# A change to a kernel

A Trainium2 kernel in Tile. Each change is traced through the code before it is run; then its result is given, and at the end why.

## The inputs

The reference program's inputs, by name, type and shape:

~~~text
L0_attn_u: float32 [8, 512, 256]
L0_attn_in_proj_w: float32 [1552, 256]
L0_attn_conv_w: float32 [1024, 1, 4]
L0_attn_conv_b: float32 [1024]
L0_attn_dt_bias: float32 [8]
L0_attn_A_log: float32 [8]
L0_attn_D: float32 [8]
L0_attn_fc_D_w: float32 [8, 512]
L0_attn_norm_w: float32 [512]
L0_attn_out_proj_w: float32 [256, 512]
L0_ffn_Wr: float32 [256, 8]
L0_ffn_br: float32 [8]
L0_ffn_W1: float32 [8, 256, 1024]
L0_ffn_b1: float32 [8, 1024]
L0_ffn_W2: float32 [8, 1024, 256]
L0_ffn_b2: float32 [8, 256]
L1_attn_Wq: float32 [256, 256]
L1_attn_Wk: float32 [256, 256]
L1_attn_Wv: float32 [256, 256]
L1_attn_Wo: float32 [256, 256]
L1_attn_W_down_kv: float32 [256, 64]
L1_attn_W_up_k: float32 [64, 256]
L1_attn_W_up_v: float32 [64, 256]
L1_ffn_router_w: float32 [8, 256]
L1_ffn_router_b: float32 [8]
L1_ffn_experts_inter: float32 [7, 256, 1024]
L1_ffn_experts_out: float32 [7, 1024, 256]
~~~

## The kernel

This version passes the check below. Parts that the changes do not touch are left out, as marked.

~~~python
from contextlib import ExitStack
import concourse.bass as bass
import concourse.tile as tile
from concourse import mybir
from concourse._compat import with_exitstack
from concourse.masks import make_identity
FP = mybir.dt.float32
I32 = mybir.dt.int32
AF = mybir.ActivationFunctionType
ALU = mybir.AluOpType
AX = mybir.AxisListType
PSUM = bass.MemoryType.PSUM
DRAM = bass.MemoryType.DRAM
P = 128
B, S, DM = 8, 512, 256
NT = B * S
NTILE = NT // P
TPB = S // P
KC = DM // P
EPS = 1e-5
DI, NH, HD, DS = 512, 8, 64, 128
HC = DI // P
NXBC = 8
NE, FF = 8, 1024
FC = FF // P
NBLK = (NT + NE * (P - 1)) // P
CAP = NT // NE
NE1 = NE - 1
NSLOT1 = NE1 * CAP
HALF = CAP // 2
AH, AD, DL = 16, 16, 64
VW = AH * (AD + 1) + 16
CLAMP = 10000.0
DECAY = 0.01 * 0.01
def bc(ap, axis, shape):
    return ap.unsqueeze(axis).to_broadcast(shape)
@with_exitstack
def tile_kernel(ctx: ExitStack, tc: tile.TileContext, t, out: bass.AP):
    nc = tc.nc
    V, A, G, T, Y = nc.vector, nc.scalar, nc.gpsimd, nc.tensor, nc.sync
    const = ctx.enter_context(tc.tile_pool(name="const", bufs=1))
    res = ctx.enter_context(tc.tile_pool(name="res", bufs=1))
    dram = ctx.enter_context(tc.tile_pool(name="dram", bufs=1, space=DRAM))
    def ctile(name, shape, dtype=FP, pool=None):
        return (pool or const).tile(shape, dtype, name=name, tag=name)
    def load(name, shape, pool=None):
        w = ctile("w_" + name, shape, pool=pool)
        Y.dma_start(out=w, in_=t[name])
        return w
    ident = ctile("ident", [P, P])
    make_identity(nc, ident)
    ones = ctile("ones", [P, P])
    G.memset(ones, 1.0)
    def triangle(name, op, cm, step):
        m = ctile(name, [P, P])
        G.affine_select(out=m, in_=ones, pattern=[[step, P]], compare_op=op, fill=0.0, base=0, channel_multiplier=cm)
        return m
# ... lines 58 to 62 left out
    G.iota(pidx, pattern=[[0, 1]], base=0, channel_multiplier=1, allow_small_or_imprecise_dtypes=True)
    iota_e = ctile("iota_e", [P, NE])
    G.iota(iota_e, pattern=[[1, NE]], base=-NE, channel_multiplier=0, allow_small_or_imprecise_dtypes=True)
    iota_t = ctile("iota_t", [P, NTILE])
    G.iota(iota_t, pattern=[[P, NTILE]], base=0, channel_multiplier=0, allow_small_or_imprecise_dtypes=True)
    iota_b = ctile("iota_b", [P, NBLK])
    G.iota(iota_b, pattern=[[1, NBLK]], base=0, channel_multiplier=0, allow_small_or_imprecise_dtypes=True)
    zero = ctile("zero", [P, DM])
    G.memset(zero, 0.0)
    x_sb = res.tile([P, NTILE, DM], FP, name="x_sb", tag="x_sb")
    xnT = res.tile([P, KC, NT], FP, name="xnT", tag="xnT")
    xd0 = dram.tile([NBLK * P, DM], FP, name="xd0", tag="xd0")
    yd0 = dram.tile([NBLK * P, DM], FP, name="yd0", tag="yd0")
    xd1 = dram.tile([NSLOT1, DM], FP, name="xd1", tag="xd1")
    yd1 = dram.tile([NSLOT1 + 1, DM], FP, name="yd1", tag="yd1")
    for b in range(B):
# ... lines 79 to 81 left out
        )
    def clear(dst, rows):
        n = rows // P
        A.dma_start(out=dst.rearrange("(p r) d -> p r d", p=P), in_=bc(zero, 1, [P, n, DM]))
    clear(xd0, NBLK * P)
    clear(xd1, NSLOT1)
    A.dma_start(out=yd1[NSLOT1 : NSLOT1 + 1, :], in_=zero[0:1, :])
    def norm_and_project(xn, w_proj, n_proj, proj, pool, psum):
        for b in range(B):
            mv = pool.tile([P, TPB, 2], FP, name="mv", tag="mv")
            for c in range(TPB):
                st = pool.tile([P, 6], FP, name="st", tag="st", bufs=4)
                V.bn_stats(st, x_sb[:, b * TPB + c, :])
                V.bn_aggr(mv[:, c, :], st)
            ve = pool.tile([P, TPB], FP, name="ve", tag="ve")
# ... lines 97 to 103 left out
            for k in range(KC):
                tp = psum.tile([P, S], FP, name="tp", tag="tp", bufs=3)
# ... lines 106 to 108 left out
            pp = psum.tile([P, TPB, n_proj], FP, name="pp", tag="pp", bufs=2)
# ... lines 110 to 116 left out
    def rsqrt(pool, v, shape):
        sq = pool.tile(shape, FP, name="rq_s", tag="rq_s")
        A.activation(sq, v, AF.Sqrt)
        r = pool.tile(shape, FP, name="rq_r", tag="rq_r")
        V.reciprocal(r, sq)
        h = pool.tile(shape, FP, name="rq_h", tag="rq_h")
        V.tensor_tensor(h, r, r, ALU.mult)
        V.tensor_tensor(h, h, v, ALU.mult)
        V.tensor_scalar(h, h, -0.5, 1.5, ALU.mult, ALU.add)
        V.tensor_tensor(r, r, h, ALU.mult)
        return r
    E3 = [P, NTILE, NE]
    def softmax_experts(pool, logits, bias):
        pr = pool.tile(E3, FP, name="pr", tag="pr")
        V.tensor_tensor(pr, logits, bc(bias, 1, E3), ALU.add)
        m = pool.tile([P, NTILE], FP, name="sm_m", tag="sm_m")
        V.tensor_reduce(m, pr, AX.X, ALU.max)
        V.tensor_tensor(pr, pr, bc(m, 2, E3), ALU.subtract)
        A.activation(pr, pr, AF.Exp)
        V.tensor_reduce(m, pr, AX.X, ALU.add)
        V.reciprocal(m, m)
        V.tensor_tensor(pr, pr, bc(m, 2, E3), ALU.mult)
        return pr
    def first_max(pool, pr, tag):
        m = pool.tile([P, NTILE], FP, name="fm_m" + tag, tag="fm_m" + tag)
        V.tensor_reduce(m, pr, AX.X, ALU.max)
        oh = pool.tile(E3, FP, name="fm_o" + tag, tag="fm_o" + tag)
        V.tensor_tensor(oh, pr, bc(m, 2, E3), ALU.is_equal)
        V.tensor_tensor(oh, oh, bc(iota_e, 1, E3), ALU.mult)
        i = pool.tile([P, NTILE], FP, name="fm_i" + tag, tag="fm_i" + tag)
        V.tensor_reduce(i, oh, AX.X, ALU.min)
        V.tensor_tensor(oh, bc(i, 2, E3), bc(iota_e, 1, E3), ALU.is_equal)
        return m, oh
    def ranks(pool, psum, mask):
        flat = mask.rearrange("p t e -> p (t e)")
        pre = psum.tile([P, NTILE * NE], FP, name="pre", tag="pp", bufs=2)
        T.matmul(pre, row_lt, flat, start=True, stop=True)
        tot = psum.tile([P, NTILE * NE], FP, name="tot", tag="pp", bufs=2)
        T.matmul(tot, ones, flat, start=True, stop=True)
        total = pool.tile(E3, FP, name="rk_t", tag="rk_t")
# ... lines 157 to 159 left out
        while sh < NTILE:
            nxt = pool.tile(E3, FP, name="rk_c", tag="rk_c", bufs=2)
# ... lines 162 to 165 left out
        rank = pool.tile(E3, FP, name="rk_r", tag="rk_r")
        V.tensor_tensor(rank, cum, total, ALU.subtract)
        V.tensor_tensor(rank, rank, pre.rearrange("p (t e) -> p t e", e=NE), ALU.add)
        n = pool.tile([P, NE], FP, name="rk_n", tag="rk_n")
        V.tensor_copy(n, cum[:, NTILE - 1, :])
        return rank, n
    def slots_of(pool, oh, where, tag):
        pick = pool.tile(E3, FP, name="so_p", tag="so_p")
        V.tensor_tensor(pick, oh, where, ALU.mult)
        s = pool.tile([P, NTILE], FP, name="so_s" + tag, tag="so_s" + tag)
        V.tensor_reduce(s, pick, AX.X, ALU.add)
        return s
    l0 = ctx.enter_context(ExitStack())
    l0c = l0.enter_context(tc.tile_pool(name="l0c", bufs=1))
# ... lines 180 to 194 left out
    sel = l0c.tile([NH, HC, P], FP, name="sel", tag="sel")
# ... lines 196 to 204 left out
    dt = l0c.tile(D3, FP, name="dt", tag="dt")
    da = l0c.tile(D3, FP, name="da", tag="da")
    gate = l0c.tile([P, NTILE], FP, name="gate", tag="gate")
    slot0 = l0c.tile([P, NTILE], I32, name="slot0", tag="slot0")
    w_idx = l0c.tile([P, NBLK], I32, name="w_idx", tag="w_idx")
    blk_oh = l0c.tile([NE, NBLK], FP, name="blk_oh", tag="blk_oh")
    xs = ctx.enter_context(ExitStack())
    xn = xs.enter_context(tc.tile_pool(name="x0", bufs=1, side="right")).tile(
        [P, NTILE, DM], FP, name="xn0", tag="xn0"
    )
    with tc.tile_pool(name="r0", bufs=2) as pool, tc.tile_pool(name="r0b", bufs=1) as big, tc.tile_pool(
        name="r0p", bufs=2, space=PSUM
    ) as psum:
        proj = big.tile([P, NTILE, 2 * NH + NE], FP, name="proj0", tag="proj0")
# ... lines 219 to 223 left out
        over = big.tile([P, NE, NTILE], FP, name="over", tag="over")
        V.tensor_tensor(over, bc(n, 2, [P, NE, NTILE]), bc(iota_t, 1, [P, NE, NTILE]), ALU.is_gt)
        nb = big.tile([P, NE], FP, name="nb", tag="nb")
        V.tensor_reduce(nb, over, AX.X, ALU.add)
        end = big.tile([P, NE], FP, name="end", tag="end")
# ... lines 229 to 231 left out
        first = big.tile([P, NE], FP, name="first", tag="first")
# ... lines 233 to 237 left out
        past = big.tile(B3, FP, name="past", tag="past")
        V.tensor_tensor(past, bc(end[:, : NE - 1], 1, B3), bc(iota_b, 2, B3), ALU.is_le)
        be = big.tile([P, NBLK], FP, name="be", tag="be")
# ... lines 241 to 249 left out
        v = big.tile(D3, FP, name="sp_v", tag="sp_v")
        V.tensor_tensor(v, proj[:, :, : 2 * NH], bc(dt_bias, 1, D3), ALU.add)
        u = big.tile(D3, FP, name="sp_u", tag="sp_u")
        A.activation(u, v, AF.Abs)
        A.activation(u, u, AF.Exp, scale=-1.0)
        z = big.tile(D3, FP, name="sp_z", tag="sp_z")
# ... lines 256 to 258 left out
        z2 = big.tile(D3, FP, name="sp_z2", tag="sp_z2")
# ... lines 260 to 269 left out
        ea = big.tile([P, 2 * NH], FP, name="ea", tag="ea")
# ... lines 271 to 273 left out
    with tc.tile_pool(name="m1", bufs=1) as p1, tc.tile_pool(name="m2", bufs=2) as p2, tc.tile_pool(
        name="mp", bufs=1, space=PSUM
    ) as psum, ExitStack() as es:
        def bank(name, shape):
            return psum.tile(shape, FP, name=name, tag="bank", bufs=4)
        def banks(name, shape):
            return psum.tile(shape, FP, name=name, tag="banks", bufs=2)
        def expert_block(j):
            xd = e2.tile([P, DM], FP, name="xd", tag="xd")
            Y.dma_start(out=xd, in_=xd0[j * P : (j + 1) * P, :])
            gat = dict(in_offset=bass.IndirectOffsetOnAxis(ap=w_idx[:, j : j + 1], axis=0), out_offset=None)
            w1 = e2.tile([P, KC * FF], FP, name="w1", tag="w1")
            G.indirect_dma_start(out=w1, in_=t["w1"], bounds_check=NE * P - 1, oob_is_err=False, **gat)
            w2 = e1.tile([P, FC * DM], FP, name="w2", tag="w2")
            G.indirect_dma_start(out=w2, in_=t["w2"], bounds_check=NE * P - 1, oob_is_err=False, **gat)
            b1 = e2.tile([P, FC], FP, name="b1", tag="b1")
            G.indirect_dma_start(out=b1, in_=t["b1"], bounds_check=NE * P - 1, oob_is_err=False, **gat)
            ohb = e2.tile([NE, P], FP, name="ohb", tag="ohb")
# ... lines 292 to 295 left out
            xdT = e2.tile([P, DM], FP, name="xdT", tag="xdT")
            A.copy(xdT, tp)
            hp = banks("h_ps", [P, FC, P])
            hT = e1.tile([P, FC, P], FP, name="hT", tag="hT")
# ... lines 300 to 314 left out
            yo = e2.tile([P, DM], FP, name="yo", tag="yo")
            A.copy(yo, yp)
            Y.dma_start(out=yd0[j * P : (j + 1) * P, :], in_=yo)
        def scan_chunk(c, d, b, xc, x_tok, b_tok, st, yT, step):
# ... lines 319 to 325 left out
            HP = [P, NH, HD]
            au = p1.tile(H3, FP, name="au", tag="au")
# ... lines 328 to 334 left out
            mt = p2.tile(H3, FP, name="mt", tag="mt")
# ... lines 336 to 338 left out
            cbm = p2.tile([P, P], FP, name="cbm", tag="cbm")
            V.tensor_tensor(cbm, cb, msk, ALU.mult)
            V.tensor_tensor(mt, mt, bc(cbm, 1, H3), ALU.mult)
            xdt = p2.tile([P, DI], FP, name="xdt", tag="xdt")
# ... lines 343 to 357 left out
            if not first:
                ar = p1.tile([P, NH, HD], FP, name="ar", tag="ar")
# ... lines 360 to 366 left out
                ex = p2.tile([P, HC, P], FP, name="ex", tag="ex")
# ... lines 368 to 373 left out
            if not last:
# ... lines 375 to 377 left out
                dec = p2.tile([P, 2, NH], FP, name="dec", tag="dec")
                A.activation(dec, dp, AF.Exp)
                xdd = p1.tile([P, DI], FP, name="xdd", tag="xdd")
# ... lines 381 to 392 left out
        def state_space(b):
            toks = slice(b * S, (b + 1) * S)
            zs = p1.tile([P, HC, S], FP, name="zs", tag="zs")
            xc = p1.tile([P, NXBC, S], FP, name="xc", tag="xc")
            for o in range(HC + NXBC):
# ... lines 398 to 406 left out
                cv = p2.tile([P, S], FP, name="cv", tag="cv")
# ... lines 408 to 413 left out
            x_tok = p1.tile([P, TPB, DI], FP, name="x_tok", tag="x_tok")
            b_tok = p1.tile([P, TPB, 2, P], FP, name="b_tok", tag="b_tok")
# ... lines 416 to 425 left out
            yT = p1.tile([P, HC, S], FP, name="yT", tag="yT")
# ... lines 427 to 429 left out
            fd = p1.tile([NH, S], FP, name="fd", tag="fd")
# ... lines 431 to 439 left out
            st = [p1.tile([P, DI], FP, name=f"st{d}", tag=f"st{d}") for d in range(2)]
# ... lines 441 to 452 left out
            ms = p2.tile([P, TPB], FP, name="ms", tag="ms")
# ... lines 454 to 461 left out
        done = 0
        for b in range(B):
            state_space(b)
            if b == 0:
                xs.close()
                e1 = es.enter_context(tc.tile_pool(name="e1", bufs=1, side="right"))
                e2 = es.enter_context(tc.tile_pool(name="e2", bufs=2, side="right"))
# ... lines 469 to 474 left out
            for i in range(NTILE - TPB if b == B - 1 else 0, NTILE if b == B - 1 else NTILE - TPB):
                yg = e2.tile([P, DM], FP, name="yg", tag="xd")
# ... lines 477 to 484 left out
    l1c = ctx.enter_context(tc.tile_pool(name="l1c", bufs=1))
    w_r = load("w_r", [P, KC, NE], l1c)
    rb = load("rb", [P, NE], l1c)
# ... lines 488 to 493 left out
    Y.dma_start(out=hv[:DL, :, :AD], in_=t["w_uv"])
    G.memset(hv[DL : DL + 1, :, AD : AD + 1], 1.0)
    NBAND = 2 * S - P
    band = l1c.tile([P, NBAND], FP, name="band", tag="band")
    G.iota(band, pattern=[[1, NBAND]], base=P - S, channel_multiplier=-1, allow_small_or_imprecise_dtypes=True)
    A.activation(band, band, AF.Abs)
    A.activation(band, band, AF.Exp, scale=-DECAY)
    slot1 = [l1c.tile([P, NTILE], I32, name=f"slot1{k}", tag=f"slot1{k}") for k in range(2)]
    wsel = [l1c.tile([P, NTILE], FP, name=f"wsel{k}", tag=f"wsel{k}") for k in range(2)]
    xn = xs.enter_context(tc.tile_pool(name="x1", bufs=1, side="right")).tile(
        [P, NTILE, DM], FP, name="xn1", tag="xn1"
    )
    with tc.tile_pool(name="r1", bufs=2) as pool, tc.tile_pool(name="r1b", bufs=1) as big, tc.tile_pool(
        name="r1p", bufs=2, space=PSUM
    ) as psum:
        proj = big.tile([P, NTILE, NE], FP, name="proj1", tag="proj1")
# ... lines 510 to 512 left out
        rest = big.tile(E3, FP, name="rest", tag="rest")
# ... lines 514 to 516 left out
        mask = big.tile(E3, FP, name="mask", tag="mask")
        for m, oh in ((m1, oh1), (m2, oh2)):
            pos = big.tile([P, NTILE], FP, name="pos", tag="pos")
# ... lines 520 to 522 left out
        rank, _ = ranks(big, psum, mask)
        noop = big.tile([P, NTILE], FP, name="noop", tag="noop")
        V.tensor_tensor(noop, pr[:, :, NE1], mask[:, :, NE1], ALU.mult)
        valid = big.tile(E3, FP, name="valid", tag="valid")
        V.tensor_scalar(valid, rank, float(CAP), None, ALU.is_lt)
        G.memset(valid[:, :, NE1 : NE1 + 1], 0.0)
        base = big.tile([P, NE], FP, name="base", tag="base")
        V.tensor_scalar(base, iota_e, float(CAP), float(NE * CAP - NSLOT1), ALU.mult, ALU.add)
        V.tensor_tensor(rank, rank, bc(base, 1, E3), ALU.add)
        for k, (m, oh) in enumerate(((m1, oh1), (m2, oh2))):
            V.tensor_tensor(oh, oh, valid, ALU.mult)
            sl = slots_of(big, oh, rank, "k")
            V.tensor_scalar(sl, sl, float(NSLOT1), None, ALU.add)
            V.tensor_copy(slot1[k], sl)
            V.tensor_copy(wsel[k], slots_of(big, oh, pr, "w"))
        for i in range(NTILE):
            xi = x_sb[:, i, :]
            V.scalar_tensor_tensor(xi, xn[:, i, :], noop[:, i : i + 1], xi, ALU.mult, ALU.add)
            for k in range(2):
                G.indirect_dma_start(
                    out=xd1, out_offset=bass.IndirectOffsetOnAxis(ap=slot1[k][:, i : i + 1], axis=0),
                    in_=xn[:, i, :], in_offset=None, bounds_check=NSLOT1 - 1, oob_is_err=False,
                )
    with tc.tile_pool(name="a1", bufs=1) as p1, tc.tile_pool(name="a2", bufs=2) as p2, tc.tile_pool(
        name="ap", bufs=1, space=PSUM
    ) as psum, ExitStack() as es:
        def bank(name, shape):
            return psum.tile(shape, FP, name=name, tag="bank", bufs=1)
        w_kv = p1.tile([P, KC, DL], FP, name="w_kv", tag="w_kv")
        w_kt = p2.tile([P, KC, DM], FP, name="w_kt", tag="qT", bufs=6)
        Y.dma_start(out=w_kt, in_=t["w_kt"])
        w_vt = p2.tile([P, KC, DM], FP, name="w_vt", tag="kT", bufs=6)
        Y.dma_start(out=w_vt, in_=t["w_vt"])
        w_dn = p1.tile([P, KC, DL], FP, name="w_dn", tag="w_dn")
        Y.dma_start(out=w_dn, in_=t["w_dn"])
        V.tensor_tensor(w_kt, w_kt, w_vt, ALU.add)
        for k in range(KC):
            wp = bank("wp", [P, DL])
            for o in range(KC):
                T.matmul(wp, w_kt[:, o, k * P : (k + 1) * P], w_dn[:, o, :], start=(o == 0), stop=(o == KC - 1))
            V.tensor_copy(w_kv[:, k, :], wp)
        def expert(e):
            w1 = e1.tile([P, KC, FF], FP, name="e_w1", tag="e_w1")
            Y.dma_start(out=w1, in_=t["ei"][e])
            w2 = e1.tile([P, FC, DM], FP, name="e_w2", tag="e_w2")
            Y.dma_start(out=w2, in_=t["eo"][e])
            for half in range(2):
                at = slice(e * CAP + half * HALF, e * CAP + (half + 1) * HALF)
                xd = e2.tile([P, 2, DM], FP, name="e_xd", tag="e_rows")
                Y.dma_start(out=xd, in_=xd1[at, :].rearrange("(c p) d -> p c d", p=P))
                xdT = e1.tile([P, KC, HALF], FP, name="e_xdT", tag="e_xdT")
                tp = bank("e_tp", [P, KC, HALF])
                for k in range(KC):
                    for c in range(2):
                        T.transpose(tp[:, k, c * P : (c + 1) * P], xd[:, c, k * P : (k + 1) * P], ident)
                A.copy(xdT, tp)
                yield
                hT = e1.tile([P, FC, HALF], FP, name="e_hT", tag="e_hT")
                for f in range(FC):
                    hp = bank("e_hp", [P, HALF])
                    for k in range(KC):
                        T.matmul(hp, w1[:, k, f * P : (f + 1) * P], xdT[:, k, :], start=(k == 0), stop=(k == KC - 1))
                    A.activation(hT[:, f, :], hp, AF.Relu)
                    yield
                yo = e2.tile([P, 2, DM], FP, name="e_yo", tag="e_rows")
                for c in range(2):
                    yp = bank("e_yp", [P, DM])
                    for f in range(FC):
                        T.matmul(yp, hT[:, f, c * P : (c + 1) * P], w2[:, f, :], start=(f == 0), stop=(f == FC - 1))
                        if f % 2 == 1 and f < FC - 1:
                            yield
                    A.copy(yo[:, c, :], yp)
                    yield
                Y.dma_start(out=yd1[at, :].rearrange("(c p) d -> p c d", p=P), in_=yo)
        def project(b, got):
            toks = slice(b * S, (b + 1) * S)
            lp = bank("lp", [DL, S])
            for k in range(KC):
                T.matmul(lp, w_kv[:, k, :], xnT[:, k, toks], start=(k == 0), stop=(k == KC - 1))
            lat = p1.tile([DL + 1, S], FP, name="lat", tag="lat")
            G.memset(lat[DL : DL + 1, :], 1.0)
            A.copy(lat[:DL, :], lp)
            yield
            for n in ("q", "k"):
                flat = p1.tile([P, KC, S], FP, name=n + "c", tag="qkc")
                for o in range(KC):
                    ps = bank(n + "p", [P, S])
                    if n == "q":
                        for k in range(KC):
                            T.matmul(
                                ps, w_q[:, k, o * P : (o + 1) * P], xnT[:, k, toks],
                                start=(k == 0), stop=(k == KC - 1),
                            )
                        A.mul(flat[:, o, :], ps, 1.0 / 16.0)
                    else:
                        T.matmul(ps, w_uk[:, o * P : (o + 1) * P], lat[:DL, :], start=True, stop=True)
                        A.copy(flat[:, o, :], ps)
                    yield
                rows = dram.tile([DM, S], FP, name=n + "d", tag=n + "d", bufs=2)
                Y.dma_start(out=rows.rearrange("(o p) s -> p o s", p=P), in_=flat)
                for g in range(4):
                    wide = p2.tile([P, S], FP, name=n + "T", tag=n + "T", bufs=6)
                    for i in range(4):
                        h = 4 * g + i
                        Y.dma_start(out=wide[32 * i : 32 * i + AD, :], in_=rows[h * AD : (h + 1) * AD, :])
                    got.append(wide)
            vt = p2.tile([P, TPB, VW], FP, name="vt", tag="vt")
            for c in range(TPB):
                vp = bank("vp", [P, VW])
                T.matmul(vp, lat[:, c * P : (c + 1) * P], w_uv, start=True, stop=True)
                A.copy(vt[:, c, :], vp)
                yield
            got.append(vt)
        def finish(b, oT):
            for c in range(TPB):
                fp = bank("fin", [P, DM])
                for j in range(KC):
                    T.matmul(fp, oT[:, j, c * P : (c + 1) * P], w_o[:, j, :], start=(j == 0), stop=(j == KC - 1))
                xi = x_sb[:, b * TPB + c, :]
                V.tensor_tensor(xi, xi, fp, ALU.add)
                yield
            finished.add(b)
            if b in combined:
                send(b)
        def send(b):
            for i in range(b * TPB, (b + 1) * TPB):
                Y.dma_start(out=out[i * P : (i + 1) * P, :], in_=x_sb[:, i, :])
        def combine(b):
            for i in range(b * TPB, (b + 1) * TPB):
                xi = x_sb[:, i, :]
                for k in range(2):
                    yg = e2.tile([P, DM], FP, name="yg1", tag="yg1")
                    G.indirect_dma_start(
                        out=yg, out_offset=None, in_=yd1,
                        in_offset=bass.IndirectOffsetOnAxis(ap=slot1[k][:, i : i + 1], axis=0),
                        bounds_check=NSLOT1, oob_is_err=False,
                    )
                    V.scalar_tensor_tensor(xi, yg, wsel[k][:, i : i + 1], xi, ALU.mult, ALU.add)
                yield
            combined.add(b)
            if b in finished:
                send(b)
        class Step:
            def __init__(self, b, g, c, inputs):
                self.b, self.g, self.c = b, g, c
                self.q, self.k, self.v = inputs[g], inputs[4 + g], inputs[8]
            def scores(self):
                cols = slice(self.c * P, (self.c + 1) * P)
                self.sp = [psum.tile([P, S], FP, name="s_ps", tag="s_ps", bufs=4) for _ in range(4)]
                for i in range(4):
                    r = slice(32 * i, 32 * i + AD)
                    T.matmul(self.sp[i], self.q[r, cols], self.k[r, :], start=True, stop=True)
            def softmax(self):
                at = S - P - self.c * P
                self.p = []
                for i in range(4):
                    s1 = p2.tile([P, S], FP, name="s1", tag="s1", bufs=8)
                    V.tensor_scalar(s1, self.sp[i], -CLAMP, CLAMP, ALU.max, ALU.min)
                    mx = p2.tile([P, 1], FP, name="mx", tag="mx", bufs=4)
                    V.tensor_tensor_reduce(
                        out=s1, in0=s1, in1=band[:, at : at + S], scale=1.0,
                        scalar=-3.0e38, op0=ALU.mult, op1=ALU.max, accum_out=mx,
                    )
                    ng = p2.tile([P, 1], FP, name="ng", tag="ng", bufs=4)
                    G.tensor_scalar(ng, mx, -1.0, None, ALU.mult)
                    A.activation(s1, s1, AF.Exp, bias=ng)
                    self.p.append(s1)
            def transpose(self, pT, heads):
                cc = self.c % 2
                for i in heads:
                    pp = psum.tile([P, TPB, P], FP, name="p_ps", tag="p_ps", bufs=2)
                    for k in range(TPB):
                        T.transpose(pp[:, k, :], self.p[i][:, k * P : (k + 1) * P], ident)
                    A.copy(pT[i][:, :, cc * P : (cc + 1) * P], pp)
            def values(self, pT, op, ks):
                half = self.c // 2
                for k in ks:
                    for i in range(4):
                        h = 4 * self.g + i
                        T.matmul(
                            op[32 * i : 32 * i + 32, half * 2 * P : (half + 1) * 2 * P],
                            self.v[:, k, h * (AD + 1) : h * (AD + 1) + 32], pT[i][:, k, :],
                            start=(k == 0), stop=(k == TPB - 1),
                        )
        def divide(g, op, od, rd, oT):
            os = p1.tile([P, S], FP, name="os", tag="os")
            V.tensor_copy(os, op)
            Y.dma_start(out=od[g].rearrange("i r s -> (i r) s"), in_=os)
            if g % 2 == 0:
                return
            j = g // 2
            sm = p2.tile([P, 32], FP, name="sm", tag="sm")
            for gg in range(2):
                Y.dma_start(out=oT[64 * gg : 64 * gg + 64, j, :], in_=od[2 * j + gg, :, :AD, :])
                Y.dma_start(
                    out=sm[64 * gg : 64 * gg + 64, :],
                    in_=od[2 * j + gg, :, AD, :].rearrange("i (p f) -> i p f", f=32),
                )
            V.reciprocal(sm, sm)
            Y.dma_start(out=rd[8 * j : 8 * j + 8, :].rearrange("h (p f) -> (h p) f", f=32), in_=sm)
            rb = p1.tile([P, S], FP, name="rb", tag="rb")
            Y.dma_start(out=rb, in_=bc(rd[8 * j : 8 * j + 8, :], 1, [8, AD, S]))
            G.tensor_tensor(oT[:, j, :], oT[:, j, :], rb, ALU.mult)
        got = []
        for _ in project(0, got):
            pass
        xs.close()
        e1 = es.enter_context(tc.tile_pool(name="f1", bufs=1, side="right"))
        e2 = es.enter_context(tc.tile_pool(name="f2", bufs=2, side="right"))
        with tc.manual_schedule(engines={mybir.EngineType.PE}):
            finished, combined = set(), set()
            urgent, idle, rows = [], [expert(e) for e in range(NE1)], [combine(b) for b in range(B)]
            def fill(n=1):
                for _ in range(n):
                    while queue := urgent or idle:
                        try:
                            next(queue[0])
                            break
                        except StopIteration:
                            queue.pop(0)
            def gather():
                try:
                    next(rows[0])
                except StopIteration:
                    rows.pop(0)
            steps = [(b, g, c) for b in range(B) for g in range(4) for c in range(TPB)]
            step = Step(*steps[0], got)
            step.scores()
            step.softmax()
            behind = None
            coming = []
            for n, (b, g, c) in enumerate(steps):
                if g == 0 and c == 0:
                    od = dram.tile([4, 4, 32, S], FP, name="od", tag="od", bufs=2)
                    rd = dram.tile([AH, S], FP, name="rd", tag="rd", bufs=2)
                    oT = p1.tile([P, KC, S], FP, name="oT", tag="oT")
                if g == 1 and c == 0 and b + 1 < B:
                    coming = []
                    urgent.append(project(b + 1, coming))
                if c == 0:
                    op = psum.tile([P, S], FP, name="o_ps", tag="o_ps", bufs=1)
                if c % 2 == 0:
                    pT = [p2.tile([P, TPB, 2 * P], FP, name="pT", tag="pT", bufs=7) for _ in range(4)]
                last = n + 1 == len(steps)
                if not last:
                    if steps[n + 1][1:] == (0, 0):
                        while urgent:
                            fill()
                        got = coming
                    ahead = Step(*steps[n + 1], got)
                    ahead.scores()
                    ahead.softmax()
                begun = n >= 6
                if begun:
                    fill(2)
                if behind:
                    behind(range(2) if c % 2 == 0 else range(2, 4))
                    if c % 2 == 1:
                        behind = None
                if begun:
                    fill()
                step.transpose(pT, (0, 1))
                if begun:
                    fill()
                step.transpose(pT, (2, 3))
                if c % 2 == 1:
                    def behind(ks, step=step, pT=pT, op=op, oT=oT, od=od, rd=rd):
                        step.values(pT, op, ks)
                        if ks[-1] == TPB - 1 and step.c == TPB - 1:
                            divide(step.g, op, od, rd, oT)
                            if step.g == 3:
                                urgent.append(finish(step.b, oT))
                    if last:
                        behind(range(4))
                if not last:
                    step = ahead
                if not idle and rows:
                    gather()
            while urgent or idle:
                fill()
            while rows:
                gather()
def layout(i):
    import numpy as np
    def rows(w):
        return w.reshape(-1, P, w.shape[-1]).transpose(1, 0, 2)
    def cols(v):
        return v.reshape(-1, P).T
    def every(v):
        return np.tile(v[None, :], (P, 1))
    w_in = i["L0_attn_in_proj_w"].T
    n_in = w_in.shape[1] - 2 * NH
    a = {
        "u": i["L0_attn_u"].reshape(NT, DM),
        "w_in": rows(w_in[:, :n_in]),
        "w_small": rows(np.concatenate([w_in[:, n_in:], i["L0_ffn_Wr"]], axis=1)),
        "w_out": rows(i["L0_attn_out_proj_w"].T),
        "norm_w": cols(i["L0_attn_norm_w"]),
        "conv_w": rows(i["L0_attn_conv_w"].reshape(-1, 4)),
        "conv_b": cols(i["L0_attn_conv_b"]),
        "d_rep": cols(np.repeat(i["L0_attn_D"], HD)),
        "d_col": i["L0_attn_D"].reshape(NH, 1),
        "fcd": rows(i["L0_attn_fc_D_w"].T),
        "dt_bias": every(np.tile(i["L0_attn_dt_bias"], 2)),
        "a_log": every(np.tile(i["L0_attn_A_log"], 2)),
        "br": every(i["L0_ffn_br"]),
        "b2": i["L0_ffn_b2"],
        "w1": i["L0_ffn_W1"].reshape(NE, KC, P, FF).transpose(0, 2, 1, 3).reshape(NE * P, KC * FF),
        "w2": i["L0_ffn_W2"].reshape(NE, FC, P, DM).transpose(0, 2, 1, 3).reshape(NE * P, FC * DM),
        "b1": i["L0_ffn_b1"].reshape(NE, FC, P).transpose(0, 2, 1).reshape(NE * P, FC),
        "w_r": rows(i["L1_ffn_router_w"].T),
        "rb": every(i["L1_ffn_router_b"]),
        "w_q": rows(i["L1_attn_Wq"]),
        "w_kt": rows(i["L1_attn_Wk"].T),
        "w_vt": rows(i["L1_attn_Wv"].T),
        "w_o": rows(i["L1_attn_Wo"]),
        "w_dn": rows(i["L1_attn_W_down_kv"]),
        "w_uk": i["L1_attn_W_up_k"],
        "w_uv": i["L1_attn_W_up_v"].reshape(DL, AH, AD),
        "ei": i["L1_ffn_experts_inter"].reshape(NE1, KC, P, FF).transpose(0, 2, 1, 3),
        "eo": i["L1_ffn_experts_out"].reshape(NE1, FC, P, DM).transpose(0, 2, 1, 3),
    }
    return {k: np.ascontiguousarray(v) for k, v in a.items()}
def build(arrays):
    import concourse.bacc as bacc
    nc = bacc.Bacc("TRN2", target_bir_lowering=False, num_devices=1)
    t = {
        k: nc.dram_tensor(f"in_{k}_dram", v.shape, mybir.dt.from_np(v.dtype), kind="ExternalInput").ap()
        for k, v in arrays.items()
    }
    out = nc.dram_tensor("out_0_dram", (NT, DM), FP, kind="ExternalOutput").ap()
    with tile.TileContext(nc) as tc:
        tile_kernel(tc, t, out)
    return nc
def kernel(**inputs):
    import numpy as np
    from concourse.bass_utils import run_bass_kernel_spmd
    arrays = layout({k: np.asarray(v) for k, v in inputs.items()})
    nc = build(arrays)
    r = run_bass_kernel_spmd(nc, [{f"in_{k}_dram": v for k, v in arrays.items()}], core_ids=[0])
    return r.results[0]["out_0_dram"].reshape(B, S, DM)
~~~

## The check

Each version is built for the chip and then run in the instruction-level simulator with its race detector on. The run must end, and the outputs must be finite and agree with the reference within bounds. A version can fail by a data race, a semaphore race, a deadlock, NaN or inf, wrong values, a read of memory that it has not written, or a refusal by the build. The simulator fills memory that was never written with NaN and refuses most reads of bytes that still belong to an earlier tile. Tile gives a tile its slot at its first write; tiles of one tag take their slots in the order in which the code first writes them, while other ready work may be reordered; a deadlock over slots is found when the kernel is built.

## Change 1, to the kernel above

~~~diff
--- before.py
+++ after.py
@@ -561,39 +561,54 @@
             for o in range(KC):
                 T.matmul(wp, w_kt[:, o, k * P : (k + 1) * P], w_dn[:, o, :], start=(o == 0), stop=(o == KC - 1))
             V.tensor_copy(w_kv[:, k, :], wp)
-        def expert(e):
+        def expert_rows(e, half):
+            at = slice(e * CAP + half * HALF, e * CAP + (half + 1) * HALF)
+            xd = e2.tile([P, 2, DM], FP, name="e_xd", tag="e_rows")
+            Y.dma_start(out=xd, in_=xd1[at, :].rearrange("(c p) d -> p c d", p=P))
+            return xd
+        def expert_w1(e):
             w1 = e1.tile([P, KC, FF], FP, name="e_w1", tag="e_w1")
             Y.dma_start(out=w1, in_=t["ei"][e])
-            w2 = e1.tile([P, FC, DM], FP, name="e_w2", tag="e_w2")
-            Y.dma_start(out=w2, in_=t["eo"][e])
-            for half in range(2):
-                at = slice(e * CAP + half * HALF, e * CAP + (half + 1) * HALF)
-                xd = e2.tile([P, 2, DM], FP, name="e_xd", tag="e_rows")
-                Y.dma_start(out=xd, in_=xd1[at, :].rearrange("(c p) d -> p c d", p=P))
-                xdT = e1.tile([P, KC, HALF], FP, name="e_xdT", tag="e_xdT")
-                tp = bank("e_tp", [P, KC, HALF])
-                for k in range(KC):
+            return w1
+        def experts():
+            w1, xd = expert_w1(0), expert_rows(0, 0)
+            for e in range(NE1):
+                w2 = e1.tile([P, FC, DM], FP, name="e_w2", tag="e_w2")
+                Y.dma_start(out=w2, in_=t["eo"][e])
+                for half in range(2):
+                    at = slice(e * CAP + half * HALF, e * CAP + (half + 1) * HALF)
+                    xdT = e1.tile([P, KC, HALF], FP, name="e_xdT", tag="e_xdT")
+                    tp = bank("e_tp", [P, KC, HALF])
+                    for k in range(KC):
+                        for c in range(2):
+                            T.transpose(tp[:, k, c * P : (c + 1) * P], xd[:, c, k * P : (k + 1) * P], ident)
+                    A.copy(xdT, tp)
+                    yield
+                    hT = e1.tile([P, FC, HALF], FP, name="e_hT", tag="e_hT")
+                    for f in range(FC):
+                        hp = bank("e_hp", [P, HALF])
+                        for k in range(KC):
+                            T.matmul(
+                                hp, w1[:, k, f * P : (f + 1) * P], xdT[:, k, :], start=(k == 0), stop=(k == KC - 1)
+                            )
+                        A.activation(hT[:, f, :], hp, AF.Relu)
+                        yield
+                    if half == 0:
+                        xd = expert_rows(e, 1)
+                    elif e + 1 < NE1:
+                        w1, xd = expert_w1(e + 1), expert_rows(e + 1, 0)
+                    yo = e2.tile([P, 2, DM], FP, name="e_yo", tag="e_rows")
                     for c in range(2):
-                        T.transpose(tp[:, k, c * P : (c + 1) * P], xd[:, c, k * P : (k + 1) * P], ident)
-                A.copy(xdT, tp)
-                yield
-                hT = e1.tile([P, FC, HALF], FP, name="e_hT", tag="e_hT")
-                for f in range(FC):
-                    hp = bank("e_hp", [P, HALF])
-                    for k in range(KC):
-                        T.matmul(hp, w1[:, k, f * P : (f + 1) * P], xdT[:, k, :], start=(k == 0), stop=(k == KC - 1))
-                    A.activation(hT[:, f, :], hp, AF.Relu)
-                    yield
-                yo = e2.tile([P, 2, DM], FP, name="e_yo", tag="e_rows")
-                for c in range(2):
-                    yp = bank("e_yp", [P, DM])
-                    for f in range(FC):
-                        T.matmul(yp, hT[:, f, c * P : (c + 1) * P], w2[:, f, :], start=(f == 0), stop=(f == FC - 1))
-                        if f % 2 == 1 and f < FC - 1:
-                            yield
-                    A.copy(yo[:, c, :], yp)
-                    yield
-                Y.dma_start(out=yd1[at, :].rearrange("(c p) d -> p c d", p=P), in_=yo)
+                        yp = bank("e_yp", [P, DM])
+                        for f in range(FC):
+                            T.matmul(
+                                yp, hT[:, f, c * P : (c + 1) * P], w2[:, f, :], start=(f == 0), stop=(f == FC - 1)
+                            )
+                            if f % 2 == 1 and f < FC - 1:
+                                yield True
+                        A.copy(yo[:, c, :], yp)
+                        yield
+                    Y.dma_start(out=yd1[at, :].rearrange("(c p) d -> p c d", p=P), in_=yo)
         def project(b, got):
             toks = slice(b * S, (b + 1) * S)
             lp = bank("lp", [DL, S])
@@ -638,8 +653,10 @@
                 fp = bank("fin", [P, DM])
                 for j in range(KC):
                     T.matmul(fp, oT[:, j, c * P : (c + 1) * P], w_o[:, j, :], start=(j == 0), stop=(j == KC - 1))
+                fo = e2.tile([P, DM], FP, name="fo", tag="fo", bufs=2)
+                A.copy(fo, fp)
                 xi = x_sb[:, b * TPB + c, :]
-                V.tensor_tensor(xi, xi, fp, ALU.add)
+                G.tensor_tensor(xi, xi, fo, ALU.add)
                 yield
             finished.add(b)
             if b in combined:
@@ -647,46 +664,56 @@
         def send(b):
             for i in range(b * TPB, (b + 1) * TPB):
                 Y.dma_start(out=out[i * P : (i + 1) * P, :], in_=x_sb[:, i, :])
-        def combine(b):
-            for i in range(b * TPB, (b + 1) * TPB):
-                xi = x_sb[:, i, :]
+        def combine():
+            held = []
+            for i in range(NTILE):
+                held.append((i, [e2.tile([P, DM], FP, name="yg1", tag="row1", bufs=4) for _ in range(2)]))
                 for k in range(2):
-                    yg = e2.tile([P, DM], FP, name="yg1", tag="yg1")
                     G.indirect_dma_start(
-                        out=yg, out_offset=None, in_=yd1,
+                        out=held[-1][1][k], out_offset=None, in_=yd1,
                         in_offset=bass.IndirectOffsetOnAxis(ap=slot1[k][:, i : i + 1], axis=0),
                         bounds_check=NSLOT1, oob_is_err=False,
                     )
-                    V.scalar_tensor_tensor(xi, yg, wsel[k][:, i : i + 1], xi, ALU.mult, ALU.add)
                 yield
-            combined.add(b)
-            if b in finished:
-                send(b)
+                if i:
+                    add(*held.pop(0))
+            add(*held.pop(0))
+        def add(i, yg):
+            xi = x_sb[:, i, :]
+            for k in range(2):
+                V.scalar_tensor_tensor(xi, yg[k], wsel[k][:, i : i + 1], xi, ALU.mult, ALU.add)
+            b = i // TPB
+            if i % TPB == TPB - 1:
+                combined.add(b)
+                if b in finished:
+                    send(b)
         class Step:
             def __init__(self, b, g, c, inputs):
                 self.b, self.g, self.c = b, g, c
                 self.q, self.k, self.v = inputs[g], inputs[4 + g], inputs[8]
             def scores(self):
                 cols = slice(self.c * P, (self.c + 1) * P)
-                self.sp = [psum.tile([P, S], FP, name="s_ps", tag="s_ps", bufs=4) for _ in range(4)]
+                at = S - P - self.c * P
+                sp = [psum.tile([P, S], FP, name="s_ps", tag="s_ps", bufs=4) for _ in range(4)]
                 for i in range(4):
                     r = slice(32 * i, 32 * i + AD)
-                    T.matmul(self.sp[i], self.q[r, cols], self.k[r, :], start=True, stop=True)
-            def softmax(self):
-                at = S - P - self.c * P
-                self.p = []
+                    T.matmul(sp[i], self.q[r, cols], self.k[r, :], start=True, stop=True)
+                self.p = [p2.tile([P, S], FP, name="s1", tag="s1", bufs=12) for _ in range(4)]
+                self.ng = []
                 for i in range(4):
-                    s1 = p2.tile([P, S], FP, name="s1", tag="s1", bufs=8)
-                    V.tensor_scalar(s1, self.sp[i], -CLAMP, CLAMP, ALU.max, ALU.min)
-                    mx = p2.tile([P, 1], FP, name="mx", tag="mx", bufs=4)
+                    V.tensor_scalar(self.p[i], sp[i], -CLAMP, CLAMP, ALU.max, ALU.min)
+                for i in range(4):
+                    mx = p2.tile([P, 1], FP, name="mx", tag="mx", bufs=12)
                     V.tensor_tensor_reduce(
-                        out=s1, in0=s1, in1=band[:, at : at + S], scale=1.0,
+                        out=self.p[i], in0=self.p[i], in1=band[:, at : at + S], scale=1.0,
                         scalar=-3.0e38, op0=ALU.mult, op1=ALU.max, accum_out=mx,
                     )
-                    ng = p2.tile([P, 1], FP, name="ng", tag="ng", bufs=4)
+                    ng = p2.tile([P, 1], FP, name="ng", tag="ng", bufs=12)
                     G.tensor_scalar(ng, mx, -1.0, None, ALU.mult)
-                    A.activation(s1, s1, AF.Exp, bias=ng)
-                    self.p.append(s1)
+                    self.ng.append(ng)
+            def exps(self, heads):
+                for i in heads:
+                    A.activation(self.p[i], self.p[i], AF.Exp, bias=self.ng[i])
             def transpose(self, pT, heads):
                 cc = self.c % 2
                 for i in heads:
@@ -694,9 +721,9 @@
                     for k in range(TPB):
                         T.transpose(pp[:, k, :], self.p[i][:, k * P : (k + 1) * P], ident)
                     A.copy(pT[i][:, :, cc * P : (cc + 1) * P], pp)
-            def values(self, pT, op, ks):
+            def values(self, pT, op):
                 half = self.c // 2
-                for k in ks:
+                for k in range(TPB):
                     for i in range(4):
                         h = 4 * self.g + i
                         T.matmul(
@@ -704,13 +731,17 @@
                             self.v[:, k, h * (AD + 1) : h * (AD + 1) + 32], pT[i][:, k, :],
                             start=(k == 0), stop=(k == TPB - 1),
                         )
-        def divide(g, op, od, rd, oT):
-            os = p1.tile([P, S], FP, name="os", tag="os")
-            V.tensor_copy(os, op)
+        def divide(b, g, op, od, rd, held):
+            os = p1.tile([P, S], FP, name="os", tag="row", bufs=2)
+            A.copy(os, op)
             Y.dma_start(out=od[g].rearrange("i r s -> (i r) s"), in_=os)
+            yield
             if g % 2 == 0:
                 return
             j = g // 2
+            if j == 0:
+                held.append(p1.tile([P, KC, S], FP, name="oT", tag="oT"))
+            oT = held[0]
             sm = p2.tile([P, 32], FP, name="sm", tag="sm")
             for gg in range(2):
                 Y.dma_start(out=oT[64 * gg : 64 * gg + 64, j, :], in_=od[2 * j + gg, :, :AD, :])
@@ -718,90 +749,99 @@
                     out=sm[64 * gg : 64 * gg + 64, :],
                     in_=od[2 * j + gg, :, AD, :].rearrange("i (p f) -> i p f", f=32),
                 )
+            yield
             V.reciprocal(sm, sm)
             Y.dma_start(out=rd[8 * j : 8 * j + 8, :].rearrange("h (p f) -> (h p) f", f=32), in_=sm)
-            rb = p1.tile([P, S], FP, name="rb", tag="rb")
+            rb = p1.tile([P, S], FP, name="rb", tag="row", bufs=2)
             Y.dma_start(out=rb, in_=bc(rd[8 * j : 8 * j + 8, :], 1, [8, AD, S]))
+            yield
+            yield
             G.tensor_tensor(oT[:, j, :], oT[:, j, :], rb, ALU.mult)
+            yield
+            if g == 3:
+                urgent.insert(0, finish(b, oT))
         got = []
         for _ in project(0, got):
             pass
         xs.close()
         e1 = es.enter_context(tc.tile_pool(name="f1", bufs=1, side="right"))
         e2 = es.enter_context(tc.tile_pool(name="f2", bufs=2, side="right"))
-        with tc.manual_schedule(engines={mybir.EngineType.PE}):
+        ENG = mybir.EngineType
+        with tc.manual_schedule(engines={ENG.PE, ENG.DVE, ENG.Activation, ENG.Pool, ENG.SP}):
             finished, combined = set(), set()
-            urgent, idle, rows = [], [expert(e) for e in range(NE1)], [combine(b) for b in range(B)]
-            def fill(n=1):
-                for _ in range(n):
-                    while queue := urgent or idle:
-                        try:
-                            next(queue[0])
-                            break
-                        except StopIteration:
-                            queue.pop(0)
-            def gather():
-                try:
-                    next(rows[0])
-                except StopIteration:
-                    rows.pop(0)
+            urgent, idle, chains = [], [experts()], []
+            rows = combine()
+            half_done = []
+            def fill():
+                while queue := half_done or urgent or idle:
+                    try:
+                        if next(queue[0]):
+                            half_done[:] = queue[:1]
+                        else:
+                            half_done.clear()
+                        return True
+                    except StopIteration:
+                        queue.pop(0)
+                return False
             steps = [(b, g, c) for b in range(B) for g in range(4) for c in range(TPB)]
-            step = Step(*steps[0], got)
-            step.scores()
-            step.softmax()
-            behind = None
-            coming = []
-            for n, (b, g, c) in enumerate(steps):
-                if g == 0 and c == 0:
-                    od = dram.tile([4, 4, 32, S], FP, name="od", tag="od", bufs=2)
-                    rd = dram.tile([AH, S], FP, name="rd", tag="rd", bufs=2)
-                    oT = p1.tile([P, KC, S], FP, name="oT", tag="oT")
-                if g == 1 and c == 0 and b + 1 < B:
-                    coming = []
-                    urgent.append(project(b + 1, coming))
-                if c == 0:
-                    op = psum.tile([P, S], FP, name="o_ps", tag="o_ps", bufs=1)
-                if c % 2 == 0:
-                    pT = [p2.tile([P, TPB, 2 * P], FP, name="pT", tag="pT", bufs=7) for _ in range(4)]
-                last = n + 1 == len(steps)
-                if not last:
-                    if steps[n + 1][1:] == (0, 0):
-                        while urgent:
-                            fill()
-                        got = coming
-                    ahead = Step(*steps[n + 1], got)
-                    ahead.scores()
-                    ahead.softmax()
+            N = len(steps)
+            done = []
+            pT, op, pair = {}, {}, None
+            inputs = {0: got}
+            for n in range(N + 3):
+                if n < N:
+                    b, g, c = steps[n]
+                    if (g, c) == (2, 0) and b + 1 < B:
+                        inputs[b + 1] = []
+                        urgent.append(project(b + 1, inputs[b + 1]))
+                    if (g, c) == (0, 0):
+                        od = dram.tile([4, 4, 32, S], FP, name="od", tag="od", bufs=2)
+                        rd = dram.tile([AH, S], FP, name="rd", tag="rd", bufs=2)
+                        scratch = (od, rd, [])
+                    now = Step(b, g, c, inputs[b])
+                    now.scratch = scratch
+                    done.append(now)
+                    now.scores()
+                for chain in list(chains):
+                    if next(chain, "end") == "end":
+                        chains.remove(chain)
                 begun = n >= 6
                 if begun:
-                    fill(2)
-                if behind:
-                    behind(range(2) if c % 2 == 0 else range(2, 4))
-                    if c % 2 == 1:
-                        behind = None
+                    fill()
+                if 1 <= n <= N:
+                    done[n - 1].exps((0, 1))
+                m = n - 2
+                if m >= 0 and m % 2 == 0 and m >= 2:
+                    s = done[m - 1]
+                    if s.c == 1:
+                        s_op = psum.tile([P, S], FP, name="o_ps", tag="o_ps", bufs=1)
+                    s.values(s_pT, s_op)
+                    if s.c == TPB - 1:
+                        chains.append(divide(s.b, s.g, s_op, *s.scratch))
+                        next(chains[-1])
+                if 0 <= m < N:
+                    if m % 2 == 0:
+                        s_pT = [p2.tile([P, TPB, 2 * P], FP, name="pT", tag="pT", bufs=5) for _ in range(4)]
+                    done[m].transpose(s_pT, (0, 1))
                 if begun:
                     fill()
-                step.transpose(pT, (0, 1))
+                if 1 <= n <= N:
+                    done[n - 1].exps((2,))
+                if 0 <= m < N:
+                    done[m].transpose(s_pT, (2, 3))
+                if 1 <= n <= N:
+                    done[n - 1].exps((3,))
                 if begun:
-                    fill()
-                step.transpose(pT, (2, 3))
-                if c % 2 == 1:
-                    def behind(ks, step=step, pT=pT, op=op, oT=oT, od=od, rd=rd):
-                        step.values(pT, op, ks)
-                        if ks[-1] == TPB - 1 and step.c == TPB - 1:
-                            divide(step.g, op, od, rd, oT)
-                            if step.g == 3:
-                                urgent.append(finish(step.b, oT))
-                    if last:
-                        behind(range(4))
-                if not last:
-                    step = ahead
-                if not idle and rows:
-                    gather()
-            while urgent or idle:
-                fill()
-            while rows:
-                gather()
+                    if not fill():
+                        next(rows, None)
+                    if n % 2 and not fill():
+                        next(rows, None)
+            while fill() or chains:
+                for chain in list(chains):
+                    if next(chain, "end") == "end":
+                        chains.remove(chain)
+            for _ in rows:
+                pass
 def layout(i):
     import numpy as np
     def rows(w):
~~~

### Trace

1. Hunks in order.
 - `expert(e)` becomes `expert_rows`, `expert_w1` and one generator `experts()`. Tags `e_w1`, `e_w2`, `e_xdT`, `e_hT` (one slot each), `e_rows` (two) and `bank` (one PSUM bank). The mid-`yp` yield is now `yield True`.
 - `finish`: new tile `fo` (2 × 1 KiB); the add moves from Vector to GpSimd.
 - `combine` covers all 32 tiles; tag `row1`, 4 slots; the adds lag the gathers by one tile.
 - `Step`: `s1` 8→12, `mx`/`ng` 4→12; `exps` split off.
 - `values` runs all `k` at once; `divide` is a generator; `os` and `rb` share tag `row` (2); `oT` is made in `divide`.
 - The main loop runs 131 trips; `pT` 7→5; the manual schedule covers five engines; `project` starts at `(2, 0)` and the forced drain is gone.

2. Rule for deadlock. With five engines in code order, a wait is safe if it points to an instruction emitted earlier. Each reuse of a slot is therefore safe if it follows, in emission order, the last access of the tile it replaces. The steps below test most of the tags. Constants: NT=4096, CAP=512, HALF=256, NTILE=32, N=128.

3. `e_rows`, two slots. First writes go xd(0,0), xd(0,1), yo0, xd(1,0), yo1. xd(0,1) comes after the transposes of xd(0,0). yo0 takes xd(0,0)'s slot while xd(0,1) waits. xd(1,0) is issued after half 1's transposes, so xd(0,1) is done. yo1 needs yo0's slot, and yo0's store was emitted at the end of half 0. `w1` for e+1 is loaded after all `hp` matmuls of half 1, and `w2` after all `yp` of e. Each reuse follows its release.

4. Can another generator take `bank` while `yp` is open across a yield? `yield True` makes `half_done[:] = queue[:1]`, and `fill` picks `half_done or urgent or idle`, so only that generator runs until the falsy yield after `A.copy(yo[:, c, :], yp)`. The yields of `project`, `finish` and the `hp` loop all follow the evacuation of their bank. `half_done[:] = queue[:1]` with queue being `half_done` itself is harmless. Closed by those lines.

5. Step tiles. Trip n writes step n's four `s1`, replacing those of step n-3. Step n-3 was transposed at trip n-1 (`m = n - 2`). Its `ng` was last read by `exps` at trip n-2. The `s_ps` of step n are reused after step n-1's clamps, which were emitted a trip earlier. Trip 0 has no `exps` and no transposes; trip 128 runs `exps` of step 127; trip 129 transposes it; trip 130 has m=128 and calls `values` for it. Every step is exponentiated before it is transposed.

6. `pT`: at even m, `values` of step m-1 is emitted before the four new `pT` are written. Step m writes `cc=0` and m+1 writes `cc=1`, so both halves exist at m+2. Four live tiles suffice of five. `s_op` is made at `s.c == 1`, filled for half 0, then at c=3 for half 1; `next(chains[-1])` emits `A.copy(os, op)` at once, before the next `s_op`. Zero regions: the four groups lie in different quadrants, which the Trainium skill's PSUM page treats as independent, and half 1's start comes after half 0's group has ended. Half 0's data stays, since only bits are cleared.

7. `divide` timing. For step index 4k+3 the chain begins at n=4k+6. An odd g reads `od` at n+1, issues `rd`/`rb` at n+2, idles at n+3, multiplies at n+4, and ends at n+5. `row`: os0, os1, rb, os2, os3, rb; os0's store precedes rb, os1's store precedes os2, and the multiply reading rb (n+4, chains run before `values`) precedes os3. `sm` has two slots and is consumed at n+2. No early reuse.

8. `oT`, one slot, is the sharpest case: is it rewritten while `finish(b-1)` has yet to read? `finish(b-1)` enters `urgent` at the front at trip 16(b-1)+23. The next `oT` is first written by chain g=1 at n=16b+11, which is 16(b-1)+27. Trips 23 to 26 give 4+3+4+3=14 fills; `finish` needs 4, plus at most a few for an open `yp`. All reads precede the new write.

9. Are `inputs[b+1]` complete without the removed drain? `project` is appended at n=16b+8 and needed at 16b+16. Eight trips give 28 fills. It needs 9 yields and one more call to append `vt`; `finish(b-1)` and an open `yp` add under 8. All nine entries exist. Slots for `qT`/`kT`: six; q(b+1) g=2,3 reuse q(b) g=0,1, last read by `scores` at 16b+3 and 16b+7, before `project` starts at 16b+8. `vt(b+1)` replaces `vt(b-1)`, last read at n=16b+2. That explains the move from `(1, 0)` to `(2, 0)`.

10. `combine`. i=0 and i=1 fill four slots; the add for 0 comes before the gather for 2. The last `add(*held.pop(0))` takes tile 31. Can it read `yd1` too early? `next(rows, None)` runs only if `fill()` returned False, so `experts()` has ended and all stores to `yd1` are emitted; DRAM tile dependencies order the rest. Work: 14×17=238 expert fills, 63 of `project`, 32 of `finish`; trips 6 to 130 offer about 437, and the tail drains anyway. `while fill() or chains` still advances the final chain when `fill()` is False, then runs `finish(7)`. `send` fires from whichever of `finished` and `combined` comes last, so all eight batches are stored once.

11. Operands. `fo` is in SBUF, so GpSimd's add touches no PSUM; `A.copy` may read PSUM. `x_sb` is updated by Vector and GpSimd, with Tile's dependencies tracking the overlap. `fo` is fully written before it is read.

12. Space, bytes per partition. res 65536. p1: 512+512+2048+4096+4096+4096=15360. p2: 12288+12288+9216+24576+20480+256, plus about 768 for `mx`/`ng` at 32 each =79872. e1: 8192+8192+2048+8192=26624. e2: 4096+4096+2048=10240. l1c, with the named weights in the left-out lines taken from their layouts, about 10464. const about 4448 if four triangles stand in the left-out lines. The sum is near 212544 against about 208 KiB. Growth is about +4 KiB of e2, +8 KiB of `s1`, -8 KiB of `pT`, +0.5 KiB. It fits by little, and the left-out declarations prevent an exact total.

13. Weighing. Slot order, queue draining, bank exclusivity and indices all hold on the printed lines. The riskiest access is the rewrite of `oT` at 16b+11, closed by `urgent.insert(0, finish(b, oT))` and 14 available fills. What remains is a narrow space margin, which would be a build refusal. The forecast is a pass.

Verdict before the run: it passes the check (chance of passing: 80 in 100).

### Result

The version passed the check. It also gave the right result on a Trainium2 chip.

## Why change 1 passed

A near version deadlocked:

~~~text
DeadlockException: Deadlock detected!
Tile lp_11759 (needed by I-11760, InstMatmult from kernel.py::616) is waiting for a slot of tag 'bank' of pool 'ap' (bufs=1); all of that tag's slots are held by e_yp_11718.
If the tiles on a line above must be live at the same time, raise bufs= for their tag or give some of them another tag.
  line 896, in kernel: nc = build(arrays)
  line 889, in build: with tile.TileContext(nc) as tc:
~~~

From that version to this one (the hunks that bear on the fault; 7 others are left out):

~~~diff
--- before.py
+++ after.py
@@ -606,5 +606,5 @@
                             )
                             if f % 2 == 1 and f < FC - 1:
-                                yield
+                                yield True
                         A.copy(yo[:, c, :], yp)
                         yield
@@ -769,8 +772,12 @@
             urgent, idle, chains = [], [experts()], []
             rows = combine()
+            half_done = []
             def fill():
-                while queue := urgent or idle:
+                while queue := half_done or urgent or idle:
                     try:
-                        next(queue[0])
+                        if next(queue[0]):
+                            half_done[:] = queue[:1]
+                        else:
+                            half_done.clear()
                         return True
                     except StopIteration:
~~~

The easiest place to break is the single `bank` slot across the yields inside an open `e_yp`. `experts()` pauses after f=1, 3 and 5, with more matmuls into that tile still to come. If `fill` then picks another generator, its new `bank` tile needs a slot whose remaining users are emitted later.

The near version had a bare `yield` there and `queue := urgent or idle`. Its message names this: `lp_11759` waits for tag 'bank', held by `e_yp_11718`. Now `yield True` sets `half_done[:] = queue[:1]`, and `half_done or urgent or idle` resumes `experts()` until `A.copy(yo[:, c, :], yp)` is emitted. The deciding rule, that a slot must be released before its next holder's users, comes from the message and the stated check.

The original kernel also had the bare yield. What protected it was phase: each batch has 64 fills, 13 for `project` and `finish`, leaving 51 = 3 × 17 expert calls. The first `project` is queued before any expert call; later urgent work arrives after 3 or 9 calls of a 17-call half, never at the open positions 10 to 12 or 14 to 16. The passing version has 56 fills per batch, so this phase is lost. The near version's loop is not printed; if it had the same fills and still started `project` at `(1, 0)`, `project(3)` arrives at n=36 after 83 expert calls, 83 mod 17 = 15, in an open `yp`: likely the failing `lp`.

The trace in hindsight. Step 4 decided it: it asked whether another generator could take `bank` during an open `yp` and closed that with the right lines. Step 13 ranked `oT` as riskiest, but the near run broke on `bank`.

Step 9 is false where, right after the `vt` sentence, it says "That explains the move". The last read of `vt(b-1)`, at 16b+2, already precedes the old start at 16b+4. The q and k tiles of g=1, last read at 16b+7, are the ones that need care.

The recounted 14, 28, 238 and 437 hold. Step 12 rested on left-out declarations; the pass settles that the build found space, and the chip run gave the right result.

To carry over. When generators share a one-slot PSUM tag and a change alters how often they are advanced, check every yield taken while a tile of that tag still has accesses to come, and whether the picker can switch there.
